# Epoch-wise adjacency build: PSUM evacuation in two parts per epoch, two stores per window, and their semaphores

A Trainium2 kernel in raw Bass, reviewed for correctness before it was run.

## The reference

~~~python
import numpy as np
import jax
import jax.numpy as jnp
def _softmax(x, axis=-1):
    return jax.nn.softmax(x, axis=axis)
def _gelu(x):
    return jax.nn.gelu(x, approximate=True)
def _silu(x):
    return jax.nn.silu(x)
def _sigmoid(x):
    return jax.nn.sigmoid(x)
def _layernorm(x, axis=-1, eps=1e-05):
    m = jnp.mean(x, axis=axis, keepdims=True)
    v = jnp.var(x, axis=axis, keepdims=True)
    return (x - m) / jnp.sqrt(v + eps)
def _scatter_add(tgt, idx, src, axis=0):
    return tgt.at[idx].add(src)
def _segment_sum(src, seg, n):
    return jax.ops.segment_sum(src, seg, n)
kernel_name = 'mk_gnn_preln_d4_gnn_r32_c1ab6c'
def setup_inputs(seed: int=0):
    np.random.seed(seed)
    _w = jnp.asarray
    def _rec_inputs():
        import jax
        import jax.numpy as jnp
        _gk = jax.random.key(seed)
        x = -0.0003713 + 1 * jax.random.normal(jax.random.fold_in(_gk, 1), (3125, 128), jnp.float32)
        _s = jax.random.randint(jax.random.fold_in(_gk, 2), (50000,), 0, 3125, jnp.int32)
        _d = jax.random.randint(jax.random.fold_in(_gk, 3), (50000,), 0, 3125, jnp.int32)
        _loop = jnp.arange(3125, dtype=jnp.int32)
        src = jnp.concatenate([_s, _d, _loop])
        dst = jnp.concatenate([_d, _s, _loop])
        _o = jnp.argsort(dst, stable=True)
        src = src[_o]
        dst = dst[_o]
        edge_type_8 = jax.random.randint(jax.random.fold_in(_gk, 13), (103125,), 0, 8, jnp.int32)
        return (x, src, dst, edge_type_8)
    x, src, dst, edge_type_8 = _rec_inputs()
    def _L0_gnn_setup():
        import jax, jax.numpy as jnp
        import numpy as np
        N_NODES = 3125
        N_EDGES = 50000
        D_IN = 128
        D_OUT = 128
        EPS = 1e-05
        key = jax.random.key(seed)
        ks = jax.random.split(key, 5)
        x = jax.random.normal(ks[0], (N_NODES, D_IN), dtype=jnp.float32)
        edge_index = jax.random.randint(ks[1], (2, N_EDGES), 0, N_NODES, dtype=jnp.int64)
        scale = 1.0 / np.sqrt(D_IN)
        W_root = jax.random.normal(ks[2], (D_IN, D_OUT), dtype=jnp.float32) * scale
        W_rel = jax.random.normal(ks[3], (D_IN, D_OUT), dtype=jnp.float32) * scale
        b_rel = jax.random.normal(ks[4], (D_OUT,), dtype=jnp.float32) * 0.01
        gamma = jnp.ones((D_OUT,), dtype=jnp.float32)
        beta = jnp.zeros((D_OUT,), dtype=jnp.float32)
        return {'x': x, 'edge_index': edge_index, 'W_root': W_root, 'W_rel': W_rel, 'b_rel': b_rel, 'gamma': gamma, 'beta': beta}
    _L0_gnn_all = _L0_gnn_setup()
    _L0_gnn_in = {k: v for k, v in _L0_gnn_all.items() if k in ('W_root', 'W_rel', 'b_rel', 'gamma', 'beta')}
    del _L0_gnn_all
    def _L1_gnn_setup():
        import jax, jax.numpy as jnp
        import numpy as np
        N_NODES = 50000
        N_EDGES = 25000
        D_IN = 128
        D_HID = 128
        key = jax.random.key(seed)
        ks = jax.random.split(key, 9)
        s_in = 1.0 / np.sqrt(D_IN)
        s_hid = 1.0 / np.sqrt(D_HID)
        return {'x': jax.random.normal(ks[0], (N_NODES, D_IN), dtype=jnp.float32), 'W_self0': jax.random.normal(ks[1], (D_HID, D_IN), dtype=jnp.float32) * s_in, 'W_neigh0': jax.random.normal(ks[2], (D_HID, D_IN), dtype=jnp.float32) * s_in, 'b0': jnp.zeros((D_HID,), dtype=jnp.float32), 'W_self1': jax.random.normal(ks[3], (D_HID, D_HID), dtype=jnp.float32) * s_hid, 'W_neigh1': jax.random.normal(ks[4], (D_HID, D_HID), dtype=jnp.float32) * s_hid, 'b1': jnp.zeros((D_HID,), dtype=jnp.float32), 'edge_src': jax.random.randint(ks[5], (N_EDGES,), 0, N_NODES, dtype=jnp.int32), 'edge_dst': jax.random.randint(ks[6], (N_EDGES,), 0, N_NODES, dtype=jnp.int32)}
    _L1_gnn_all = _L1_gnn_setup()
    _L1_gnn_in = {k: v for k, v in _L1_gnn_all.items() if k in ('W_self0', 'W_neigh0', 'b0', 'W_self1', 'W_neigh1', 'b1')}
    del _L1_gnn_all
    def _L2_gnn_setup():
        import jax, jax.numpy as jnp
        import numpy as np
        N, E, DIM, HEADS = (1250, 20000, 128, 8)
        HD = DIM // HEADS
        NEG_SLOPE = 0.2
        key = jax.random.key(seed)
        ks = jax.random.split(key, 10)
        s = 1.0 / np.sqrt(DIM)
        return {'x': jax.random.normal(ks[0], (N, DIM), dtype=jnp.float32), 'edge_index': jax.random.randint(ks[1], (2, E), 0, N, dtype=jnp.int64), 'W_src': jax.random.normal(ks[2], (DIM, DIM), dtype=jnp.float32) * s, 'b_src': jnp.zeros((DIM,), dtype=jnp.float32), 'W_dst': jax.random.normal(ks[3], (DIM, DIM), dtype=jnp.float32) * s, 'b_dst': jnp.zeros((DIM,), dtype=jnp.float32), 'att': jax.random.normal(ks[4], (HEADS, HD), dtype=jnp.float32) * (1.0 / np.sqrt(HD)), 'bias_out': jnp.zeros((DIM,), dtype=jnp.float32), 'ln_gamma': jnp.ones((DIM,), dtype=jnp.float32), 'ln_beta': jnp.zeros((DIM,), dtype=jnp.float32)}
    _L2_gnn_all = _L2_gnn_setup()
    _L2_gnn_in = {k: v for k, v in _L2_gnn_all.items() if k in ('W_src', 'b_src', 'W_dst', 'b_dst', 'att', 'bias_out', 'ln_gamma', 'ln_beta')}
    del _L2_gnn_all
    def _L3_gnn_setup():
        import jax, jax.numpy as jnp
        import numpy as np
        N_ENT = 3125
        def _rgcn_layer(x, W, SW, b, src, dst, rel):
            xt = jnp.einsum('nd,rde->rne', x, W)
            msg = xt[rel, src]
            agg = jax.ops.segment_sum(msg, dst, num_segments=x.shape[0])
            return jax.nn.relu(agg + x @ SW + b)
        key = jax.random.key(seed)
        ks = jax.random.split(key, 8)
        d, R, E = (128, 8, 18750)
        scale = 1.0 / np.sqrt(d)
        return {'entity_emb': jax.random.normal(ks[0], (N_ENT, d), dtype=jnp.float32), 'w1': jax.random.normal(ks[1], (R, d, d), dtype=jnp.float32) * scale, 'sl1': jax.random.normal(ks[2], (d, d), dtype=jnp.float32) * scale, 'b1': jnp.zeros((d,), dtype=jnp.float32), 'w2': jax.random.normal(ks[3], (R, d, d), dtype=jnp.float32) * scale, 'sl2': jax.random.normal(ks[4], (d, d), dtype=jnp.float32) * scale, 'b2': jnp.zeros((d,), dtype=jnp.float32), 'edge_index': jax.random.randint(ks[5], (2, E), 0, N_ENT, dtype=jnp.int64), 'edge_type': jax.random.randint(ks[6], (E,), 0, R, dtype=jnp.int64)}
    _L3_gnn_all = _L3_gnn_setup()
    _L3_gnn_in = {k: v for k, v in _L3_gnn_all.items() if k in ('w1', 'sl1', 'b1', 'w2', 'sl2', 'b2')}
    del _L3_gnn_all
    return {'x': x, 'src': src, 'dst': dst, 'edge_type_8': edge_type_8, 'L0_gnn_W_root': _L0_gnn_in['W_root'], 'L0_gnn_W_rel': _L0_gnn_in['W_rel'], 'L0_gnn_b_rel': _L0_gnn_in['b_rel'], 'L0_gnn_gamma': _L0_gnn_in['gamma'], 'L0_gnn_beta': _L0_gnn_in['beta'], 'L1_gnn_W_self0': _L1_gnn_in['W_self0'], 'L1_gnn_W_neigh0': _L1_gnn_in['W_neigh0'], 'L1_gnn_b0': _L1_gnn_in['b0'], 'L1_gnn_W_self1': _L1_gnn_in['W_self1'], 'L1_gnn_W_neigh1': _L1_gnn_in['W_neigh1'], 'L1_gnn_b1': _L1_gnn_in['b1'], 'L2_gnn_W_src': _L2_gnn_in['W_src'], 'L2_gnn_b_src': _L2_gnn_in['b_src'], 'L2_gnn_W_dst': _L2_gnn_in['W_dst'], 'L2_gnn_b_dst': _L2_gnn_in['b_dst'], 'L2_gnn_att': _L2_gnn_in['att'], 'L2_gnn_bias_out': _L2_gnn_in['bias_out'], 'L2_gnn_ln_gamma': _L2_gnn_in['ln_gamma'], 'L2_gnn_ln_beta': _L2_gnn_in['ln_beta'], 'L3_gnn_w1': _L3_gnn_in['w1'], 'L3_gnn_sl1': _L3_gnn_in['sl1'], 'L3_gnn_b1': _L3_gnn_in['b1'], 'L3_gnn_w2': _L3_gnn_in['w2'], 'L3_gnn_sl2': _L3_gnn_in['sl2'], 'L3_gnn_b2': _L3_gnn_in['b2']}
def reference(x, src, dst, edge_type_8, L0_gnn_W_root, L0_gnn_W_rel, L0_gnn_b_rel, L0_gnn_gamma, L0_gnn_beta, L1_gnn_W_self0, L1_gnn_W_neigh0, L1_gnn_b0, L1_gnn_W_self1, L1_gnn_W_neigh1, L1_gnn_b1, L2_gnn_W_src, L2_gnn_b_src, L2_gnn_W_dst, L2_gnn_b_dst, L2_gnn_att, L2_gnn_bias_out, L2_gnn_ln_gamma, L2_gnn_ln_beta, L3_gnn_w1, L3_gnn_sl1, L3_gnn_b1, L3_gnn_w2, L3_gnn_sl2, L3_gnn_b2):
    import jax
    import jax.numpy as jnp
    def _L0_gnn_ref(x, edge_index, W_root, W_rel, b_rel, gamma, beta):
        import jax, jax.numpy as jnp
        import numpy as np
        N_NODES = 3125
        N_EDGES = 50000
        D_IN = 128
        D_OUT = 128
        EPS = 1e-05
        src = edge_index[0]
        dst = edge_index[1]
        aggr = jax.ops.segment_sum(x[src], dst, num_segments=x.shape[0])
        h = aggr @ W_rel + b_rel + x @ W_root
        mean = jnp.mean(h, axis=0)
        var = jnp.mean(jnp.square(h - mean), axis=0)
        h_norm = (h - mean) * jax.lax.rsqrt(var + EPS) * gamma + beta
        return jax.nn.relu(h_norm)
    def _L1_gnn_ref(x, W_self0, W_neigh0, b0, W_self1, W_neigh1, b1, edge_src, edge_dst):
        import jax, jax.numpy as jnp
        import numpy as np
        N_NODES = 50000
        N_EDGES = 25000
        D_IN = 128
        D_HID = 128
        N = x.shape[0]
        deg = jax.ops.segment_sum(jnp.ones(edge_dst.shape, dtype=x.dtype), edge_dst, num_segments=N)
        inv_deg = (1.0 / jnp.maximum(deg, 1.0))[:, None]
        def sage_conv(h, W_self, W_neigh, b):
            agg = jax.ops.segment_sum(h[edge_src], edge_dst, num_segments=N) * inv_deg
            return h @ W_self.T + agg @ W_neigh.T + b
        h = jax.nn.relu(sage_conv(x, W_self0, W_neigh0, b0))
        h = sage_conv(h, W_self1, W_neigh1, b1)
        return h
    def _L2_gnn_ref(x, edge_index, W_src, b_src, W_dst, b_dst, att, bias_out, ln_gamma, ln_beta):
        import jax, jax.numpy as jnp
        import numpy as np
        N, E, DIM, HEADS = (1250, 20000, 128, 8)
        HD = DIM // HEADS
        NEG_SLOPE = 0.2
        n = x.shape[0]
        loops = jnp.arange(n, dtype=edge_index.dtype)
        src = jnp.concatenate([edge_index[0], loops])
        dst = jnp.concatenate([edge_index[1], loops])
        xs = (x @ W_src + b_src).reshape(n, HEADS, HD)
        xd = (x @ W_dst + b_dst).reshape(n, HEADS, HD)
        e = xs[src] + xd[dst]
        e = jnp.where(e >= 0, e, NEG_SLOPE * e)
        logits = jnp.einsum('ehc,hc->eh', e, att)
        m = jax.ops.segment_max(logits, dst, num_segments=n)
        ex = jnp.exp(logits - m[dst])
        denom = jax.ops.segment_sum(ex, dst, num_segments=n)
        alpha = ex / denom[dst]
        msg = xs[src] * alpha[:, :, None]
        out = jax.ops.segment_sum(msg, dst, num_segments=n)
        out = out.reshape(n, DIM) + bias_out
        h = out + x
        mu = jnp.mean(h, axis=-1, keepdims=True)
        var = jnp.var(h, axis=-1, keepdims=True)
        h = (h - mu) / jnp.sqrt(var + 1e-05) * ln_gamma + ln_beta
        return jax.nn.gelu(h, approximate=False)
    def _L3_gnn_ref(entity_emb, w1, sl1, b1, w2, sl2, b2, edge_index, edge_type):
        import jax, jax.numpy as jnp
        import numpy as np
        N_ENT = 3125
        def _rgcn_layer(x, W, SW, b, src, dst, rel):
            xt = jnp.einsum('nd,rde->rne', x, W)
            msg = xt[rel, src]
            agg = jax.ops.segment_sum(msg, dst, num_segments=x.shape[0])
            return jax.nn.relu(agg + x @ SW + b)
        src, dst = (edge_index[0], edge_index[1])
        x = _rgcn_layer(entity_emb, w1, sl1, b1, src, dst, edge_type)
        x = _rgcn_layer(x, w2, sl2, b2, src, dst, edge_type)
        return x
    edge_index = jnp.stack([src, dst])
    h = jnp.maximum(_layernorm(x, axis=-1), 0.0)
    x = x + _L0_gnn_ref(h, edge_index, L0_gnn_W_root, L0_gnn_W_rel, L0_gnn_b_rel, L0_gnn_gamma, L0_gnn_beta)
    h = jnp.maximum(_layernorm(x, axis=-1), 0.0)
    x = x + _L1_gnn_ref(h, L1_gnn_W_self0, L1_gnn_W_neigh0, L1_gnn_b0, L1_gnn_W_self1, L1_gnn_W_neigh1, L1_gnn_b1, src, dst)
    h = jnp.maximum(_layernorm(x, axis=-1), 0.0)
    x = x + _L2_gnn_ref(h, edge_index, L2_gnn_W_src, L2_gnn_b_src, L2_gnn_W_dst, L2_gnn_b_dst, L2_gnn_att, L2_gnn_bias_out, L2_gnn_ln_gamma, L2_gnn_ln_beta)
    h = jnp.maximum(_layernorm(x, axis=-1), 0.0)
    x = x + _L3_gnn_ref(h, L3_gnn_w1, L3_gnn_sl1, L3_gnn_b1, L3_gnn_w2, L3_gnn_sl2, L3_gnn_b2, edge_index, edge_type_8)
    return x
_drawn_inputs = setup_inputs
def setup_inputs(seed=0):
    import zlib
    import numpy as np
    out = dict(_drawn_inputs(seed))
    spreads = {'L0_gnn_gamma': (1.0, 0.2),
     'L0_gnn_beta': (0.0, 0.1),
     'L1_gnn_b0': (0.0, 0.1),
     'L1_gnn_b1': (0.0, 0.1),
     'L2_gnn_b_src': (0.0, 0.1),
     'L2_gnn_b_dst': (0.0, 2.0),
     'L2_gnn_bias_out': (0.0, 0.1),
     'L2_gnn_ln_gamma': (1.0, 0.2),
     'L2_gnn_ln_beta': (0.0, 0.1),
     'L3_gnn_b1': (0.0, 0.449),
     'L3_gnn_b2': (0.0, 2.0)}
    factors = {'L0_gnn_b_rel': 64.0, 'L2_gnn_W_dst': 26.407}
    for name, (base, spread) in spreads.items():
        noise = np.random.default_rng([zlib.crc32(name.encode()), seed]).standard_normal(out[name].shape)
        drawn = base * np.exp(spread * noise) if base else spread * noise
        out[name] = jnp.asarray(drawn.astype(out[name].dtype))
    for name, factor in factors.items():
        out[name] = (out[name] * factor).astype(out[name].dtype)
    return out
~~~

## The kernel before

This version passed the check below.

Parts that the change does not touch are left out, as marked.

~~~python
from contextlib import ExitStack
import concourse.bass as bass
from concourse import mybir
F32 = mybir.dt.float32
I32 = mybir.dt.int32
I16 = mybir.dt.int16
F16 = mybir.dt.float16
B16 = mybir.dt.bfloat16
ALU = mybir.AluOpType
ACT = mybir.ActivationFunctionType
AX = mybir.AxisListType
ENG = mybir.EngineType
P = 128
N = 3125
E = 103125
NT = -(-N // P)
NP = NT * P
LAST = N - (NT - 1) * P
ET = -(-E // P)
U = 13
IT = ET // U
PARTS = ((0, 3), (3, 6), (6, 9), (9, 11), (11, U))
W = 4096 + P
PAIRS = 33
PW = PAIRS * P
PIECES = 2 * ET
PT = U
RING = 3
SEG = 4 * P
R = 8
HEADS = 8
HD = P // HEADS
RW = P + HEADS
NCH = 8
CH = NP // NCH
EPS = 1e-5
BIG = 1e30
STRIDE = 512 - P
BANKS = 8
HALF = 12
SUMMED = -(-(N + ET) // P)
LAST_PAIR = [min(3 * j + 3 + -(-(ET - 1) // P) - 1, SUMMED - 1) for j in range(BANKS - 1)] + [SUMMED - 1]
assert all((n + 1) * P - (ET - 1) >= STRIDE * (j + 1) for j, n in enumerate(LAST_PAIR[:-1])) and STRIDE == 3 * P
TURN_AT = (6, 11, 14, 18, 22)
LAST_TILE = [(E - N + STRIDE * (j + 1) - 1) // P for j in range(BANKS - 1)] + [ET - 1]
LASTFIRST = NP - P
HI = NT
WD = 4
CELLS = HI * WD
KT = 7
STEPS_OF = 19
SLOTS = STEPS_OF + 1
EPOCHS = 84
MOMENTS_FROM, VARIANCE_AT, ROOT_AT, SHIFT_AT, RELU_FROM = 16, 42, 44, 48, 54
STEPS = EPOCHS * STEPS_OF
QUARTER = STEPS // 4
GROUP = 4
WORDS = SLOTS // 2
WINDOWS = EPOCHS // GROUP
SPANNED = GROUP * STEPS_OF + 1
CHUNK = 112
CHUNKS = 7
HALVED = 1
WITHIN = 8
EARLY_AT = 16
NORMED = (1, 3, 6)
DST = CHUNK * WD
BLOCKS = CHUNK * CHUNKS
assert (WINDOWS - 1) * GROUP * STEPS_OF - (ET - 1) >= CHUNK and GROUP * (4 + KT) <= RELU_FROM and RELU_FROM + NT <= EPOCHS
assert (EARLY_AT - 2) * GROUP * STEPS_OF - (ET - 1) >= CHUNK and SPANNED < CHUNK
assert EPOCHS % GROUP == 0 and STEPS % 4 == 0 and STEPS >= ET + BLOCKS - 1 and KT * P >= BLOCKS
BEGUN = ((0, 4), (0, KT), (0, KT), (0, KT))
HELD = ((0, 4), (0, KT), (0, KT), (3, KT))
SIGNED = 4
MIDDLE = N // 2
assert QUARTER <= 4 * P and 3 * QUARTER - (BLOCKS - 1) >= 3 * P and BLOCKS * WD - (BLOCKS - 1) > N - ET and MIDDLE < 1567
assert BLOCKS * WD >= N and SLOTS % 4 == 0 and SLOTS // 4 * CELLS <= 512
assert PIECES <= PT * P and N + ET + P - 1 <= PW and ET % U == 0 and ET * P >= E and CH * 4 <= 2048
class Lane:
    def __init__(self, eng, sem):
        self.eng, self.sem, self.n = eng, sem, 0
    def after(self, *marks):
        if self.n:
            self.eng.wait_ge(self.sem, self.n)
        for sem, n in marks:
            self.eng.wait_ge(sem, n)
        return self.eng
    def need(self, *marks):
        for sem, n in marks:
            self.eng.wait_ge(sem, n)
        return self.eng
    def did(self, ins):
        ins.then_inc(self.sem, 1)
        self.n += 1
        return (self.sem, self.n)
    def now(self):
        return (self.sem, self.n)
class Dma:
    def __init__(self, sem):
        self.sem, self.n = sem, 0
# ... lines 101 to 106 left out
def build(nc, a, out):
    with ExitStack() as ctx:
        def sem(name):
            return ctx.enter_context(nc.semaphore(name))
        def sb(name, shape, dt=F32):
            return ctx.enter_context(nc.sbuf_tensor(name, shape, dt))
        V = Lane(nc.vector, sem("s_dve"))
        A = Lane(nc.scalar, sem("s_act"))
        T = Lane(nc.tensor, sem("s_pe"))
        G = Lane(nc.gpsimd, sem("s_pool"))
# ... lines 117 to 120 left out
        START = 16
# ... lines 122 to 126 left out
        X = sb("X", [P, NT, P])
        H = sb("H", [P, NT, P])
        trio = sb("trio", [P, 3 * NP])
        HT = trio[:, 0:NP]
# ... lines 131 to 151 left out
        ones = sb("ones", [P, P])
        zeros = sb("zeros", [P, 512], F16)
        Wt = {n: sb("w_" + n, [P, P]) for n in ("L0_rel", "L0_root", "L1_s0", "L1_n0", "L1_s1", "L1_n1",
                                                "L3_sl1", "L3_sl2")}
# ... lines 156 to 167 left out
        sums = ctx.enter_context(nc.psum_tensor("sums", [P, BANKS * 512], F32))
        pb = [sums[:, i * 512:(i + 1) * 512] for i in range(BANKS)]
        bank = sums[:, :].rearrange("p (j c) -> p j c", c=512)
        def dram(name, shape, dt=F32):
            return nc.dram_tensor(name, shape, dt, kind="Internal").ap()
        adj = dram("adj", [P, (KT * P + SPANNED) * CELLS])
        xs_t, xd_t = dram("xs_t", [NP, RW]), dram("xd_t", [W, RW])
        rel_t = [dram(f"rel_table{j}", [R * NP, P]) for j in (0, 1)]
# ... lines 176 to 188 left out
        d0z = V.did(V.after().memset(d0[:, ET:ET + U + 1], 0))
        V.did(V.after().memset(zeros[:, :], 0.0))
        onz = V.did(V.after().memset(ones[:, :], 1.0))
        dense = ExitStack()
        def tmp(stack, name, shape, dt=F32):
            return stack.enter_context(nc.sbuf_tensor(name, shape, dt))
        ground = ExitStack()
        arena = tmp(ground, "chunk_and_window", [P, CHUNK * CELLS])
        los = tmp(dense, "edge_lo", [P, EPOCHS, STEPS_OF], F16)
        cells = tmp(dense, "edge_cell", [P, EPOCHS, SLOTS], F16)
        iota_lo = tmp(dense, "iota_lo", [P, P, STEPS_OF], F16)
        iota_cell = tmp(dense, "iota_cell", [P, CELLS, 2], F16)
# ... lines 201 to 206 left out
        regrow = tmp(dense, "regrow", [1, EPOCHS * WORDS], I32)
        epochrow = tmp(dense, "epochrow", [1, WINDOWS, 16], I32)
        windowrow = tmp(dense, "windowrow", [1, WINDOWS], I32)
        early = ExitStack()
        srow = arena[:, 0:KT * P].bitcast(I32).rearrange("p (k e) -> p k e", e=P)
# ... lines 212 to 235 left out
        odd = tmp(early, "odd_epochs", [EPOCHS, 1])
        joint = tmp(early, "epoch_steps", [EPOCHS, SLOTS + 2], F16)
        carried, begun_new = tmp(early, "carried_from", [EPOCHS, 1]), tmp(early, "block_is_new", [EPOCHS, 1])
        jr, turns = tmp(early, "step_slot", [EPOCHS, STEPS_OF]), tmp(early, "slot_bank", [EPOCHS, STEPS_OF])
# ... lines 240 to 266 left out
        def quarter(j):
            return slice(j * QUARTER, (j + 1) * QUARTER)
        V.did(V.after().memset(cells[:, :, STEPS_OF:SLOTS], 0.0))
        V.did(V.after(pio).tensor_copy(pid[:, :], pid_i[:, :]))
        V.did(V.after().tensor_scalar(first_d[:, :], pid[:, :], float(WD), None, ALU.mult))
# ... lines 272 to 279 left out
        blocked = V.did(V.after().memset(bs[:, :], 1.0))
        no_last = V.did(nc.vector.memset(joint[0:1, SLOTS:SLOTS + 2], 0.0))
        ios = A.did(A.after(sio).activation(iota_s[:, :], iota_si[:, :], ACT.Copy))
        A.did(A.after(io).activation(iota[:, :], iota_i[:, :], ACT.Copy))
        A.did(A.after(cio).activation(iota_cell[:, :, :], iota_ci[:, :].unsqueeze(2).to_broadcast([P, CELLS, 2]), ACT.Copy))
        A.need(s_dlast.now(), bef)
        for g in range(SIGNED):
            at = (KT - SIGNED + g) * ET
            signed = A.did(nc.scalar.activation(lower[:, at:at + ET], dlast[:, :], ACT.Sign, bias=before_d[:, g:g + 1],
                                                scale=-1.0, accum_out=starts[:, KT - SIGNED + g:KT - SIGNED + g + 1]))
        A.need(s_tabin.now())
        centred = A.did(nc.scalar.activation(digits[:, 1], drow[:, :, :], ACT.Copy, bias=-float(MIDDLE)))
        A.did(A.after().activation(iota_lo[:, :, :], iota[:, :].unsqueeze(2).to_broadcast([P, P, STEPS_OF]), ACT.Copy))
        V.after(s_dlast.now())
        for g in range(KT - SIGNED):
# ... lines 295 to 386 left out
        LO, CELL = P * STEPS_OF // 2, SLOTS * CELLS // 2
# ... lines 388 to 398 left out
        for j in range(4):
# ... lines 400 to 419 left out
            if j == 1:
# ... lines 421 to 437 left out
                stepped = V.did(V.after().scalar_tensor_tensor(
                    out=steprow[:, 0:STEPS_OF], in0=turns[:, :], scalar=float(512 - SLOTS // 4 * CELLS), in1=jr[:, :],
                    op0=ALU.mult, op1=ALU.add))
                b0w = b0[:, :].rearrange("p (w g) -> p w g", g=GROUP)
                V.did(nc.vector.tensor_scalar(b0[:, :], steps_of[:, :, 0], -1.0, float(CELLS), ALU.add, ALU.mult))
                V.did(V.after().tensor_copy(windowrow[:, :], b0w[:, :, 0]))
                windowed = V.did(V.after().tensor_tensor(epochrow[0:1, :, 0:GROUP], b0w,
                                                         b0w[:, :, 0:1].to_broadcast([1, WINDOWS, GROUP]), ALU.subtract))
        s_regs = Dma(sem("s_register_row"))
        nc.sync.wait_ge(*stepped)
# ... lines 448 to 454 left out
        for j, n in enumerate(raw):
            A.did(nc.scalar.activation(Wt[n][:, :], pb[4][:, j * P:(j + 1) * P], ACT.Copy))
        wt_ready = A.now()
        last_evac = {b: wt_ready for b in (4, 5, 6, 7)}
# ... lines 459 to 484 left out
        def cols_of(arr, tiles):
            return arr[:, tiles[0] * P:(tiles[-1] + 1) * P]
        def to(dst, view, func=ACT.Copy):
            def evac(ps, tiles, m):
                A.need(m)
# ... lines 490 to 495 left out
        def plus_row(dst, row, then=None):
            def evac(ps, tiles, m):
# ... lines 498 to 500 left out
                m = V.did(nc.vector.tensor_tensor(dst[:, tiles[0]:tiles[-1] + 1, :],
                                                  ps.rearrange("p (t d) -> p t d", d=w), rb, ALU.add))
                return then(tiles, m) if then else m
            return evac
        def plus_own(ps, tiles, m):
# ... lines 506 to 533 left out
        def relu_tiles(tiles, dst=H):
# ... lines 535 to 537 left out
            return m
        def turn_tiles(tiles, m, on_vector=True, src=H):
            b = 4 + rot[0] % 4
            rot[0] += 1
# ... lines 542 to 544 left out
            if on_vector:
                V.need(m)
                last_evac[b] = V.did(nc.vector.tensor_copy(cols_of(HT, tiles), pb[b][:, 0:len(tiles) * P]))
            else:
                A.need(m)
                last_evac[b] = A.did(nc.scalar.activation(cols_of(HT, tiles), pb[b][:, 0:len(tiles) * P], ACT.Copy))
            return last_evac[b]
        def relu_and_turn(lo, hi, joined):
# ... lines 553 to 559 left out
        def slot(t):
            return (rows if t % (2 * U) < U else win)[:, t % U, :]
        def slot_sem(t):
            return (s_row if t % (2 * U) < U else s_odd)[t % U]
        def round_hots(i):
            return (hot, pbc)[i % 2]
        def zeros_into_banks(start, stop):
            for j in range(BANKS):
                w = 1 if stop else 512
                m = nc.tensor.matmul(pb[j][:, 0:w], zeros[:, 0:P], zeros[:, 0:w], start=start, stop=stop)
            return T.did(m)
        def clear_banks():
            T.need(A.now(), V.now())
            return zeros_into_banks(start=True, stop=False)
        def sum_in_banks(table, index, ready, at_close):
            hots0, summed0 = cnt[hots_n], cnt[summed_n]
            got0 = {s: cnt[s] for s in (*s_row, *s_odd)}
            def gather_rows_of_tiles():
                nc.gpsimd.wait_ge(*tabled)
                nc.gpsimd.wait_ge(*ready)
                for t in range(ET):
                    if t % U == 0:
                        nc.gpsimd.wait_ge(summed_n, summed0 + max(0, t - U) // U)
                    nc.gpsimd.indirect_dma_start(
                        slot(t), None, table[:, :],
                        bass.IndirectOffsetOnAxis(ap=index[:, t:t + 1], axis=0)).then_inc(slot_sem(t), 16)
            def compare_rounds():
                nc.vector.wait_ge(summed_n, summed0)
# ... lines 588 to 599 left out
            def add_tiles():
                nc.tensor.wait_ge(*placed)
                place = places(0)
                for i in range(IT):
                    nc.tensor.wait_ge(hots_n, hots0 + i + 1)
                    for k in range(U):
                        t = i * U + k
                        nc.tensor.wait_ge(slot_sem(t), got0[slot_sem(t)] + 16 * (t // (2 * U) + 1))
                        added = nc.tensor.matmul(sums[:, bass.ds(place[k], P)], slot(t), round_hots(i)[:, k, :],
                                                 start=False, stop=False)
                        if k == U - 1:
                            added.then_inc(summed_n, 1)
                        if t in LAST_TILE:
                            j = LAST_TILE.index(t)
                            closed = T.did(nc.tensor.matmul(pb[j][:, 0:1], zeros[:, 0:P], zeros[:, 0:1],
                                                            start=False, stop=True))
                            at_close(j, closed, (summed_n, summed0 + (t + 1) // U))
                    if i < IT - 1:
# ... lines 618 to 625 left out
        def own_into_banks(w):
            clear_banks()
            for j in range(BANKS):
                lo = j * STRIDE
                n = STRIDE if j < BANKS - 1 else 512
                nc.tensor.matmul(pb[j][:, 0:n], Wt[w][:, :], HT[:, lo:lo + n], start=False, stop=False)
        def fold_bank(j, dst, relu=False, **bias):
            lo, own = j * STRIDE, P if j else 0
            end = STRIDE if j < BANKS - 1 else 512
            plain = ACT.Identity if bias else ACT.Copy
            m = A.did(nc.scalar.activation(dst[:, lo + own:lo + end], pb[j][:, own:end], ACT.Relu if relu else plain, **bias))
            if j < BANKS - 1:
                m = A.did(nc.scalar.activation(dst[:, lo + STRIDE:lo + 512], pb[j][:, STRIDE:512], plain, **bias))
            if j:
                head = dst[:, lo:lo + P]
                m = V.did(V.after(m).tensor_tensor(head, head, pb[j][:, 0:P], ALU.add))
                if relu:
                    m = V.did(V.after().tensor_scalar(head, head, 0.0, None, ALU.max))
            return m
        def tiles_of_bank(j):
            return list(range(3 * j, 3 * j + 3 if j < BANKS - 1 else NT))
        def turn_bank(j, src, folded, add):
            T.need(folded[j])
            tiles = tiles_of_bank(j)
            for i, t in enumerate(tiles):
                m = T.did(nc.tensor.transpose(pb[j][:, i * P:(i + 1) * P], src[:, t * P:(t + 1) * P], ident[:, :]))
            last_evac[j] = add(pb[j][:, 0:len(tiles) * P], tiles, m)
            return tiles
        early.close()
        build = ExitStack()
        filled = [tmp(build, "adj_window", [P, (SPANNED + 1) * CELLS]), arena[:, 0:(SPANNED + 1) * CELLS]]
        G.need(V.now(), T.now(), A.now())
        wiped = [G.did(nc.gpsimd.memset(filled[j][:, SLOTS * CELLS * (1 - j):], 0.0)) for j in (0, 1)]
        G.need(copied)
        G.did(G.after().memset(seg[:, :, 1, 0:1], 1.0))
        G.did(G.after().tensor_tensor(seg[:, :, 1, 1:P], dstf[:, :, 1:P], dstf[:, :, 0:P - 1], ALU.subtract))
        G.did(G.after().tensor_scalar(seg[:, :, 0, :], seg[:, :, 1, :], 1.0, -BIG, ALU.min, ALU.mult))
        G.did(G.after().tensor_scalar(seg[:, :, 1, :], seg[:, :, 1, :], 1.0, -1.0, ALU.min, ALU.mult))
        G.did(G.after().tensor_scalar(seg[:, :, 2, :], seg[:, :, 1, :], 1.0, None, ALU.add))
        G.did(G.after().memset(seg[:, :, 1, P - 1:P], -BIG))
        G.did(G.after().tensor_copy(seg[:, :, 1, 0:P - 1], seg[:, :, 0, 1:P]))
        G.did(G.after().tensor_tensor(twice, twice, dstf, ALU.subtract))
        G.did(G.after().tensor_scalar(twice, twice, 1.0, 1.0, ALU.min, ALU.add))
        relled = G.did(G.after().tensor_tensor(relf, dstf[:, :, :],
                                               dstf[:, :, 0:1].to_broadcast([P, KT, P]), ALU.subtract))
        s_seg = Dma(sem("s_segments"))
        s_adj = sem("s_adj_stored")
        root_n = sem("s_first_root")
        s_held = [Dma(sem("s_chunk0")), Dma(sem("s_chunk1"))]
        held = [None, arena[:, :].rearrange("p (b h w) -> p b h w", h=HI, w=WD)]
        first_norm = {}
        def compare_epochs():
            V.after(lod[3])
            for e in range(1, EPOCHS):
                if e == MOMENTS_FROM:
                    V.need(s_x.now())
                if e > 1:
                    nc.vector.wait_ge(estep_n, e - 1)
                compare_epoch(e)
                if MOMENTS_FROM <= e < MOMENTS_FROM + NT:
                    tile_moments(X, [e - MOMENTS_FROM])
                if e == VARIANCE_AT:
                    first_norm["variance"] = rows_variance(0, NT)
                if e == SHIFT_AT:
                    first_norm["shift"] = rows_shift(0, NT, (root_n, 1))
        def places_of(words):
            loaded = nc.values_load_multi_w_load_instructions(
                words, engines=(ENG.PE,), min_val=0, max_val=0x7fffffff,
                skip_runtime_bounds_check_because="two places made on the chip from counts")[1]
            places = []
            for v in loaded:
                places += [v % 0x10000, v // 0x10000]
            return [nc.s_assert_within(v, 0, SPANNED * CELLS if k % SLOTS == STEPS_OF else 4096 - CELLS,
                                       skip_runtime_bounds_check_because="made on the chip") for k, v in enumerate(places)]
        def places_of_epochs(first, stop):
            places = places_of(regrow[0:1, first * WORDS:stop * WORDS])
            return {e: places[(e - first) * SLOTS:(e - first + 1) * SLOTS] for e in range(first, stop)}
        def count_edges():
            T.need(stepped)
            place = {0: places_of(stepwords[0:1, 0:WORDS])}
            T.need(celled[3], A.now())
            for e in range(EPOCHS):
                half = sums[:, (e % 2) * 2048:(e % 2 + 1) * 2048]
                if e > 1:
                    nc.tensor.wait_ge(eout_n, e - 1)
                for j in range(4):
                    lo, n = (j * 512 + 511, 1) if e > 1 else (j * 512, 512)
                    nc.tensor.matmul(half[:, lo:lo + n], zeros[:, 0:P], zeros[:, 0:n], start=True, stop=False)
                nc.tensor.wait_ge(ehot_n, e + 1)
                places = place.pop(e)
                for k in range(STEPS_OF):
                    if k % 2 == 0:
                        for v in places[k:min(k + 2, STEPS_OF)]:
                            nc.tensor.compute_val(v * 4 + 33554432)
                    m = nc.tensor.matmul(sums[:, bass.ds(places[k], CELLS)], hot_lo[e % 2][:, :, k], hot_cell[e % 2][:, k // 2, :, k % 2],
                                         start=False, stop=False)
                m.then_inc(estep_n, 1)
                for j in range(1 if e else 0, 4):
                    m = nc.tensor.matmul(half[:, j * 512 + 511:j * 512 + 512], zeros[:, 0:P], zeros[:, 0:1], start=False, stop=True)
                if e == 0:
                    T.need(regged)
                    place.update(places_of_epochs(0, 2))
                    place.update(places_of_epochs(2, GROUP))
                if e:
                    nc.tensor.wait_ge(eout_n, e)
                    if e == 1:
                        T.need(*wiped)
                    m = nc.tensor.matmul(half[:, 0:CELLS], ident[:, :],
                                     filled[(e - 1) // GROUP % 2][:, bass.ds(places[STEPS_OF], CELLS)],
                                     start=False, stop=True)
                m.then_inc(ebuilt_n, 1)
                if e + 1 < EPOCHS and e % GROUP == GROUP - 1:
                    place.update(places_of_epochs(e + 1, e + 3))
                    place.update(places_of_epochs(e + 3, e + 5))
        def move_out():
            A.need(windowed, celled[3])
            for w in range(WINDOWS):
                at = nc.values_load_multi_w_load_instructions(
                    epochrow[0:1, w, 0:GROUP], engines=(ENG.Activation,), min_val=0,
                    max_val=(SPANNED - SLOTS) * CELLS, skip_runtime_bounds_check_because="made on the chip from counts")[1]
                if w == 1:
                    nc.scalar.wait_ge(*wiped[1])
                elif w:
                    nc.scalar.wait_ge(s_adj, 16 * (w - 1))
                for g in range(GROUP):
                    e = w * GROUP + g
                    if e == 1:
                        nc.scalar.wait_ge(*wiped[0])
                    nc.scalar.wait_ge(ebuilt_n, e + 1)
                    if e:
                        nc.scalar.wait_ge(eout_n, e)
                    nc.scalar.activation(
                        filled[w % 2][:, bass.ds(at[g], SLOTS * CELLS)].rearrange("p (a c) -> p a c", a=4),
                        bank[:, (e % 2) * 4:(e % 2) * 4 + 4, 0:SLOTS // 4 * CELLS], ACT.Copy).then_inc(eout_n, 1)
                    if e == ROOT_AT:
                        A.need(first_norm["variance"])
                        nc.scalar.activation(st["sd"][:, :], st["var"][:, :], ACT.Sqrt).then_inc(root_n, 1)
                    if e == RELU_FROM:
                        A.need(first_norm["shift"], s_seg.now())
                    if RELU_FROM <= e < RELU_FROM + NT:
                        first_norm["rows"] = relu_tiles([e - RELU_FROM])
        def store_windows():
            nc.sync.wait_ge(*windowed)
            for w in range(WINDOWS):
                first = nc.sync.value_load(windowrow[0:1, w:w + 1], min_val=0, max_val=KT * P * CELLS)
                if w == WINDOWS - 1:
                    nc.sync.wait_ge(s_adj, 16 * w)
                    nc.sync.wait_ge(ebuilt_n, GROUP * w + 1)
                    load_blocks(0, 1, 0, SPANNED + 1)
                nc.sync.wait_ge(eout_n, GROUP * (w + 1))
                if w:
                    nc.sync.wait_ge(s_adj, 16 * w)
                nc.sync.dma_start(adj[:, bass.ds(first, SPANNED * CELLS)], filled[w % 2][:, 0:SPANNED * CELLS]).then_inc(s_adj, 16)
                if w == EARLY_AT:
                    load_blocks(0, 1, SPANNED + 1, CHUNK)
                if w == 3:
                    nc.sync.wait_ge(*relled)
                if 3 <= w < 3 + KT:
                    rows = slice((w - 3) * P, (w - 2) * P)
                    s_seg.did(nc.sync.dma_start(rel_tile[rows, :], relf[:, w - 3, :]))
                    s_seg.did(nc.sync.dma_start(seg_tile[rows, 3 * P:SEG], twice[:, w - 3, :]))
                    s_seg.did(nc.sync.dma_start(seg_tile[rows, 0:3 * P], seg[:, w - 3, :, :].rearrange("p a e -> p (a e)")))
        def load_blocks(c, b, lo, hi):
            s_held[b].did(nc.sync.dma_start(held[b][:, lo:hi, :, :].rearrange("p b h w -> p (b h w)"),
                                            adj[:, (c * CHUNK + lo) * CELLS:(c * CHUNK + hi) * CELLS]))
        def load_chunk(c, b, *marks):
            for mark in marks:
                nc.sync.wait_ge(*mark)
            s_held[b].did(nc.sync.dma_start(held[b][:, :, :, :].rearrange("p b h w -> p (b h w)"),
                                            adj[:, c * CHUNK * CELLS:(c + 1) * CHUNK * CELLS]))
        store_windows()
        compare_epochs()
        count_edges()
        move_out()
        T.need((ebuilt_n, EPOCHS), (eout_n, EPOCHS))
        A.need((eout_n, EPOCHS))
        V.need((estep_n, EPOCHS), (eout_n, EPOCHS))
        build.close()
        dense.close()
        dense = ExitStack()
        AT = tmp(dense, "sumsT", [P, NP])
        held[0] = tmp(dense, "adj_chunk", [P, CHUNK, HI, WD])
        dsum = B1T[:, NP - DST:NP].rearrange("p (b w) -> p b w", w=WD)
        nc.sync.wait_ge(s_adj, 16 * WINDOWS)
        nc.sync.wait_ge(eout_n, EPOCHS)
        nc.sync.wait_ge(ehot_n, EPOCHS)
        nc.sync.wait_ge(ebuilt_n, EPOCHS)
        A.need(s_seg.now())
        s_half = Dma(sem("s_half_chunk"))
        def parts_of_chunk(c, b):
            half = CHUNK // 2
            return ((0, half, s_half.now() if c == HALVED else s_held[b].now()), (half, CHUNK, s_held[b].now()))
        def aggregate(order, first, tables, drained, evict, beside=None, after=None, begun={}, within=None):
            for n, c in enumerate(order):
                b = (first + n) % 2
                T.need(drained[n % 2])
                ps = pb[n % 2][:, 0:DST]
                for lo, stop, loaded in parts_of_chunk(c, b) if beside and c == HALVED else ((0, CHUNK, s_held[b].now()),):
                    T.need(loaded)
                    for hi in range(HI):
                        if n == 0 and hi in begun:
                            T.need(begun[hi])
                        if within and n == len(order) - 1 and hi == WITHIN:
                            within()
                        m = nc.tensor.matmul(ps[:, lo * WD:stop * WD].rearrange("p (b w) -> p b w", w=WD), tables[:, hi, :],
                                             held[b][:, lo:stop, hi, :], start=(hi == 0), stop=(hi == HI - 1))
                m = T.did(m)
                extra = beside(c, b) if beside else m
                if n + 2 < len(order):
                    load_chunk(order[n + 2], b, m, extra)
                drained[n % 2] = evict(c, ps, m)
                if after:
                    after(n)
            return drained
        def dst_of(t, c):
            return t[:, c * DST:(c + 1) * DST]
        def keep(c, ps, m):
            A.need(m)
            return A.did(nc.scalar.activation(dst_of(AT, c), ps, ACT.Copy))
        def keep_mean(c, ps, m):
            V.need(m)
            return V.did(nc.vector.tensor_tensor(dst_of(AT, c), ps, dst_of(invdeg, c), ALU.mult))
        part = B1T[:, 0:CHUNK // 2 * 12 * WD].rearrange("p (b h w) -> p b h w", h=12, w=WD)
        def degrees(c, b):
# ... lines 850 to 859 left out
            t = T.did(nc.tensor.matmul(pb[2][:, 0:DST], ones[:, :], B1T[:, NP - DST:NP],
                                       start=True, stop=True))
            V.did(V.after(t).tensor_scalar(dst_of(invdeg, c), pb[2][:, 0:DST], 1.0, None, ALU.max))
            V.did(V.after().reciprocal(dst_of(invdeg, c), dst_of(invdeg, c)))
            return m
        s_half.did(nc.sync.dma_start(held[0][:, 0:CHUNK // 2, :, :].rearrange("p b h w -> p (b h w)"),
                                     adj[:, HALVED * CHUNK * CELLS:(2 * HALVED + 1) * CHUNK // 2 * CELLS]))
        load_blocks(HALVED, 0, CHUNK // 2, CHUNK)
        V.did(V.after().memset(AT[:, BLOCKS * WD:NP], 0.0))
# ... lines 869 to 907 left out
        def count_tiles(n, g):
            compare = ALU.is_le if n == "begun" else ALU.is_lt
            V.did(V.after().tensor_tensor(under, edge_of[n].unsqueeze(1).to_broadcast([P, 3, ET]),
                                          paircol[:, 3 * g:3 * g + 3].unsqueeze(2).to_broadcast([P, 3, ET]), compare))
# ... lines 912 to 927 left out
        for c in range(NCH):
            b = 4 + c % 4
            T.need(last_evac[b])
            s = slice(c * CH, (c + 1) * CH)
            nc.tensor.matmul(pb[b][:, 0:CH], Wt["L0_rel"][:, :], AT[:, s], start=True, stop=False)
            m = T.did(nc.tensor.matmul(pb[b][:, 0:CH], Wt["L0_root"][:, :], HT[:, s], start=False, stop=True))
            A.need(m)
            last_evac[b] = A.did(nc.scalar.activation(B1T[:, s], pb[b][:, 0:CH], ACT.Identity,
# ... lines 936 to 954 left out
        for n, tiles in enumerate(fours):
            b = (4, 5, 6, 7, 2, 3)[n % 6]
            T.need(columns[n], *([last_evac[b]] if b in last_evac else []))
            for j, t in enumerate(tiles):
                m = T.did(nc.tensor.transpose(pb[b][:, j * P:(j + 1) * P], HT[:, t * P:(t + 1) * P], ident[:, :]))
# ... lines 960 to 988 left out
        def products(tiles, neighbours, own):
# ... lines 990 to 992 left out
            for j, t in enumerate(tiles):
                nc.tensor.matmul(pb[b][:, j * P:(j + 1) * P], AT[:, t * P:(t + 1) * P], Wt[neighbours][:, :],
                                 start=True, stop=False)
                m = T.did(nc.tensor.matmul(pb[b][:, j * P:(j + 1) * P], HT[:, t * P:(t + 1) * P], Wt[own][:, :],
                                           start=False, stop=True))
            return b, m
        T.need(mean)
        V.need(T.now())
        done = []
        for g in range(0, NT + 4, 4):
# ... lines 1003 to 1007 left out
            if g:
                turn_tiles(*done[g // 4 - 1], on_vector=False)
        V.did(V.after(T.now()).tensor_tensor(X[:, :, :], X[:, :, :],
                                             bfull["L1_b1"][:, :].unsqueeze(1).to_broadcast([P, NT, P]), ALU.add))
# ... lines 1012 to 1037 left out
        varied = rows_variance(21, NT)
        turned = [turn_tiles(row_groups[n], rowed[n], on_vector=False, src=kept_rows) for n in (0, 1)]
        root = A.did(A.after(varied).activation(st["sd"][:, 21:NT], st["var"][:, 21:NT], ACT.Sqrt))
        A.need(rows_shift(21, NT, root))
# ... lines 1042 to 1046 left out
        HOTS = (RING + 2) * U * RW
# ... lines 1048 to 1055 left out
        KH = U * HEADS
# ... lines 1057 to 1121 left out
        KEPT = (512 - P) // U
        QUART = U * P // 4
# ... lines 1124 to 1141 left out
        STORED = (0, 16, 32, 48, 56, IT)
        NPARTS = len(PARTS)
        def gather_round_rows():
            nc.gpsimd.wait_ge(*s_src.now())
            for r in range(IT):
                if r >= RING:
                    nc.gpsimd.wait_ge(msg_n, r - RING + 1)
                for c, (lo, hi) in enumerate(PARTS):
                    for k in range(lo, hi):
                        t = r * U + k
                        nc.gpsimd.indirect_dma_start(
                            rows[r % RING][:, k * RW:(k + 1) * RW], None, xs_t[:, :],
                            bass.IndirectOffsetOnAxis(ap=srcs[:, t:t + 1], axis=0)).then_inc(s_rows[r % RING][c], 16)
        def load_round(r):
            first = nc.values_load_multi_w_load_instructions(
# ... lines 1157 to 1164 left out
            for k in range(U):
                nc.sync.dma_start(win[r % 2][:, k * RW:(k + 1) * RW], xd_t[bass.ds(first[k], P), :]).then_inc(s_win[r % 2], 16)
            if r > 1:
                nc.sync.wait_ge(flag_n, r - 1)
# ... lines 1169 to 1201 left out
        def spread_rels(r, j):
# ... lines 1203 to 1207 left out
            nc.tensor.matmul(spread, onerow[:, :], relrow[:, q % 3, j % 2 * QUART:(j % 2 + 1) * QUART],
                             start=True, stop=True).then_inc(spread_n, 1)
        def spread_flags(r):
            nc.tensor.wait_ge(s_flag[r % 2], 16 * (r // 2 + 1))
            nc.tensor.matmul(pb[5][0:KH, 0:SEG], heads[:, :, :].rearrange("k h j -> k (h j)"), flags[:, r % 2, :],
                             start=True, stop=True).then_inc(flag_n, 1)
        def turn_logits(r):
            nc.tensor.wait_ge(lg_n, NPARTS * (r + 1))
            nc.tensor.matmul(pb[4][0:KH, 0:P], line[:, :], ident[:, :], start=True, stop=False)
            nc.tensor.matmul(pb[4][0:KH, 0:P], lgs[:, :], ident[:, :], start=False, stop=True).then_inc(lt_n, 1)
        def add_edges():
            T.need(reled, wiped)
# ... lines 1220 to 1266 left out
        def positive_part(r, c):
# ... lines 1268 to 1274 left out
            nc.scalar.activation(rl[:, c, 0:(hi - lo) * P].rearrange("p (k d) -> p k d", d=P), ev[:, :, 0:P],
                                 ACT.Relu, scale=0.8).then_inc(rl_n, 1)
        def put_sums(r, c, at):
            lo, hi = PARTS[c]
            q = NPARTS * r + c
            nc.scalar.wait_ge(num_n, q + 1)
            for k in range(lo, hi):
                if r or k:
                    nc.scalar.wait_ge(out_n, r * U + k)
                nc.scalar.activation(pairs[:, bass.ds(at[k], P)], pb[6 + q % 2][:, (k - lo) * P:(k - lo + 1) * P],
                                     ACT.Copy).then_inc(out_n, 1)
        def move_rounds():
            A.need(wiped)
            positive_part(0, 0)
            positive_part(0, 1)
            for r in range(IT + 1):
# ... lines 1291 to 1294 left out
                if r < IT:
                    nc.scalar.wait_ge(flag_n, r + 1)
                    nc.scalar.activation(firsts[:, :], pb[5][0:KH, 0:P], ACT.Copy).then_inc(first_n, 1)
                    for c in range(2, NPARTS):
                        positive_part(r, c)
# ... lines 1300 to 1680 left out
def kernel(**inputs):
# ... lines 1682 to 1694 left out
    arrays = {
# ... lines 1696 to 1699 left out
        "piece_dst": np.tile(np.stack([runs[j * P:j * P + P + 2] for j in range(PT)]), (HEADS, 1)),
# ... lines 1701 to 1707 left out
    aps = {n: nc.dram_tensor("in_" + n, v.shape, mybir.dt.from_np(v.dtype), kind="ExternalInput").ap()
           for n, v in arrays.items()}
    out = nc.dram_tensor("out", (N, P), F32, kind="ExternalOutput").ap()
# ... lines 1711 to 1714 left out
~~~

## The change

The adjacency counts of one epoch fill four PSUM banks, but only the first bank depends on the block carried over from the epoch before. The change lets the Scalar engine copy banks 1 to 3 out once the epoch's steps are closed, while TensorE still adds the carry into bank 0, and then copies bank 0. Each window goes to DRAM as a rear store and a front store with their own semaphores, so a window's rear can start before the previous window's front has landed. Every epoch now opens its banks by writing zeros over all 512 columns.

~~~diff
--- before.py
+++ after.py
@@ -57,8 +57,9 @@
 GROUP = 4
 WORDS = SLOTS // 2
 WINDOWS = EPOCHS // GROUP
 SPANNED = GROUP * STEPS_OF + 1
+FRONT = (SPANNED + 1) // 2
 CHUNK = 112
 CHUNKS = 7
 HALVED = 1
 WITHIN = 8
@@ -668,9 +669,10 @@
         G.did(G.after().tensor_scalar(twice, twice, 1.0, 1.0, ALU.min, ALU.add))
         relled = G.did(G.after().tensor_tensor(relf, dstf[:, :, :],
                                                dstf[:, :, 0:1].to_broadcast([P, KT, P]), ALU.subtract))
         s_seg = Dma(sem("s_segments"))
-        s_adj = sem("s_adj_stored")
+        eclosed_n = sem("s_epoch_rear_closed")
+        s_adj, s_rear = sem("s_front_blocks_stored"), sem("s_rear_blocks_stored")
         root_n = sem("s_first_root")
         s_held = [Dma(sem("s_chunk0")), Dma(sem("s_chunk1"))]
         held = [None, arena[:, :].rearrange("p (b h w) -> p b h w", h=HI, w=WD)]
         first_norm = {}
@@ -706,11 +708,11 @@
             T.need(celled[3], A.now())
             for e in range(EPOCHS):
                 half = sums[:, (e % 2) * 2048:(e % 2 + 1) * 2048]
                 if e > 1:
-                    nc.tensor.wait_ge(eout_n, e - 1)
+                    nc.tensor.wait_ge(eout_n, 2 * (e - 1))
                 for j in range(4):
-                    lo, n = (j * 512 + 511, 1) if e > 1 else (j * 512, 512)
+                    lo, n = j * 512, 512
                     nc.tensor.matmul(half[:, lo:lo + n], zeros[:, 0:P], zeros[:, 0:n], start=True, stop=False)
                 nc.tensor.wait_ge(ehot_n, e + 1)
                 places = place.pop(e)
                 for k in range(STEPS_OF):
@@ -719,16 +721,18 @@
                             nc.tensor.compute_val(v * 4 + 33554432)
                     m = nc.tensor.matmul(sums[:, bass.ds(places[k], CELLS)], hot_lo[e % 2][:, :, k], hot_cell[e % 2][:, k // 2, :, k % 2],
                                          start=False, stop=False)
                 m.then_inc(estep_n, 1)
-                for j in range(1 if e else 0, 4):
+                for j in range(1, 4):
                     m = nc.tensor.matmul(half[:, j * 512 + 511:j * 512 + 512], zeros[:, 0:P], zeros[:, 0:1], start=False, stop=True)
+                m.then_inc(eclosed_n, 1)
                 if e == 0:
+                    m = nc.tensor.matmul(half[:, 511:512], zeros[:, 0:P], zeros[:, 0:1], start=False, stop=True)
                     T.need(regged)
                     place.update(places_of_epochs(0, 2))
                     place.update(places_of_epochs(2, GROUP))
                 if e:
-                    nc.tensor.wait_ge(eout_n, e)
+                    nc.tensor.wait_ge(eout_n, 2 * e)
                     if e == 1:
                         T.need(*wiped)
                     m = nc.tensor.matmul(half[:, 0:CELLS], ident[:, :],
                                      filled[(e - 1) // GROUP % 2][:, bass.ds(places[STEPS_OF], CELLS)],
@@ -746,18 +750,23 @@
                 if w == 1:
                     nc.scalar.wait_ge(*wiped[1])
                 elif w:
                     nc.scalar.wait_ge(s_adj, 16 * (w - 1))
+                    nc.scalar.wait_ge(s_rear, 16 * (w - 1))
                 for g in range(GROUP):
                     e = w * GROUP + g
                     if e == 1:
                         nc.scalar.wait_ge(*wiped[0])
+                    slots = SLOTS // 4 * CELLS
+                    nc.scalar.wait_ge(eclosed_n, e + 1)
+                    if e:
+                        nc.scalar.wait_ge(eout_n, 2 * e)
+                    nc.scalar.activation(
+                        filled[w % 2][:, bass.ds(at[g] + slots, 3 * slots)].rearrange("p (a c) -> p a c", a=3),
+                        bank[:, (e % 2) * 4 + 1:(e % 2) * 4 + 4, 0:slots], ACT.Copy).then_inc(eout_n, 1)
                     nc.scalar.wait_ge(ebuilt_n, e + 1)
-                    if e:
-                        nc.scalar.wait_ge(eout_n, e)
-                    nc.scalar.activation(
-                        filled[w % 2][:, bass.ds(at[g], SLOTS * CELLS)].rearrange("p (a c) -> p a c", a=4),
-                        bank[:, (e % 2) * 4:(e % 2) * 4 + 4, 0:SLOTS // 4 * CELLS], ACT.Copy).then_inc(eout_n, 1)
+                    nc.scalar.activation(filled[w % 2][:, bass.ds(at[g], slots)],
+                                         bank[:, (e % 2) * 4, 0:slots], ACT.Copy).then_inc(eout_n, 1)
                     if e == ROOT_AT:
                         A.need(first_norm["variance"])
                         nc.scalar.activation(st["sd"][:, :], st["var"][:, :], ACT.Sqrt).then_inc(root_n, 1)
                     if e == RELU_FROM:
@@ -769,14 +778,16 @@
             for w in range(WINDOWS):
                 first = nc.sync.value_load(windowrow[0:1, w:w + 1], min_val=0, max_val=KT * P * CELLS)
                 if w == WINDOWS - 1:
                     nc.sync.wait_ge(s_adj, 16 * w)
+                    nc.sync.wait_ge(s_rear, 16 * w)
                     nc.sync.wait_ge(ebuilt_n, GROUP * w + 1)
                     load_blocks(0, 1, 0, SPANNED + 1)
-                nc.sync.wait_ge(eout_n, GROUP * (w + 1))
-                if w:
-                    nc.sync.wait_ge(s_adj, 16 * w)
-                nc.sync.dma_start(adj[:, bass.ds(first, SPANNED * CELLS)], filled[w % 2][:, 0:SPANNED * CELLS]).then_inc(s_adj, 16)
+                nc.sync.wait_ge(eout_n, 2 * GROUP * (w + 1))
+                for stored, lo, hi in ((s_rear, FRONT * CELLS, SPANNED * CELLS), (s_adj, 0, FRONT * CELLS)):
+                    if w:
+                        nc.sync.wait_ge(stored, 16 * w)
+                    nc.sync.dma_start(adj[:, bass.ds(first + lo, hi - lo)], filled[w % 2][:, lo:hi]).then_inc(stored, 16)
                 if w == EARLY_AT:
                     load_blocks(0, 1, SPANNED + 1, CHUNK)
                 if w == 3:
                     nc.sync.wait_ge(*relled)
@@ -796,19 +807,20 @@
         store_windows()
         compare_epochs()
         count_edges()
         move_out()
-        T.need((ebuilt_n, EPOCHS), (eout_n, EPOCHS))
-        A.need((eout_n, EPOCHS))
-        V.need((estep_n, EPOCHS), (eout_n, EPOCHS))
+        T.need((ebuilt_n, EPOCHS), (eout_n, 2 * EPOCHS))
+        A.need((eout_n, 2 * EPOCHS))
+        V.need((estep_n, EPOCHS), (eout_n, 2 * EPOCHS))
         build.close()
         dense.close()
         dense = ExitStack()
         AT = tmp(dense, "sumsT", [P, NP])
         held[0] = tmp(dense, "adj_chunk", [P, CHUNK, HI, WD])
         dsum = B1T[:, NP - DST:NP].rearrange("p (b w) -> p b w", w=WD)
         nc.sync.wait_ge(s_adj, 16 * WINDOWS)
-        nc.sync.wait_ge(eout_n, EPOCHS)
+        nc.sync.wait_ge(s_rear, 16 * WINDOWS)
+        nc.sync.wait_ge(eout_n, 2 * EPOCHS)
         nc.sync.wait_ge(ehot_n, EPOCHS)
         nc.sync.wait_ge(ebuilt_n, EPOCHS)
         A.need(s_seg.now())
         s_half = Dma(sem("s_half_chunk"))
~~~

## The check

The check is the build for the chip, then a run in the instruction-level simulator with its race detector on. The run must end, and the outputs must be finite and agree with the reference within bounds. The ways it can end:

A. it passes
B. a data race: two accesses to the same memory (SBUF, PSUM or DRAM) that nothing orders, a PSUM bank conflict among them
C. a semaphore race: a wait that different increments can meet, or an increment or clear that is not ordered with a wait and can change what the wait sees
D. deadlock or hang: instructions wait on each other for ever, whether the build finds the cycle, the simulator stops, or the run times out
E. NaN or inf turns up in an output or on the way
F. wrong values: finite, but they differ from the reference by more than the check allows
G. a read of memory that was never written or still holds another tile's data, or an access out of bounds
H. the build refuses the kernel: no space, an operand or instruction that the hardware rules do not allow, or a check of the builder such as low-precision accumulation
I. the chip stops the program with an error

## The review, before the run

Sizes: `CELLS`=100, `SLOTS`=20, so `slots`=500. `SPANNED`=77, `FRONT`=39, 84 epochs, 21 windows.

**Early rear copy against the carry read (most delicate).** The rear copy of epoch e writes `at[g]+500` to `at[g]+2000` while the carry matmul may be reading `filled[(e-1)//GROUP % 2]` at `places[STEPS_OF]`.
- Inside one window the carried block should be the epoch's own first block, `at[g]` to `at[g]+100`, or the zero block at 7700. The table is built in omitted lines, but the 0..`SPANNED*CELLS` bound and the extra block in `filled` fit this.
- The rear ends at 5700+2000=7700 at most, so it misses both.
- At g=0 the carry reads the other buffer.
- The front copy writes the carried block only after `ebuilt_n >= e+1`.

**`eout_n`, now two per epoch.** ACT increments it in the order rear, front.
- TensorE's reuse of a half waits for `2 * (e - 1)`, so both copies of epoch e-2 are done.
- The carry and the next rear wait for `2 * e`, so both copies of epoch e-1 are done.
- The store waits for `2 * GROUP * (w + 1)`, and the closing waits use `2 * EPOCHS`. All visible waits were doubled.

**`eclosed_n`.** It sits on the close of bank 3, after all 19 steps and the closes of banks 1 and 2. Matmuls complete in order, so banks 1–3 are final. `m` is rebound before `ebuilt_n` is attached, at e=0 by the separate bank-0 close and later by the carry.

**PSUM banks.** During the rear copy TensorE touches only bank 0 of that half. During the front copy it works in the other half. There is no common bank.

**Opening with 512 columns.** Epochs 0 and 1 already did this and were closed in the same ways. Zeros set the bits, and the steps add to zero. Unused slots now hold 0 instead of old counts, and the numbers are otherwise unchanged.

**DRAM stores.** Rear w covers blocks `first_w+39` to `first_w+77`, and it may fly beside front w-1, which ends before `first_{w-1}+39`. Window starts do not decrease, so these are disjoint.
- Rear w waits for rear w-1.
- Front w is issued after the `s_rear` wait and then waits for `s_adj`, so it lands on top of both older stores.
- The columns end at 89600+7700=97300, exactly the width of `adj`.

**DMA semaphores.** Each of `s_rear` and `s_adj` has at most one store in flight, because the queue waits for 16·w before the next. No partial count can satisfy an older wait.

**Reuse of `filled`.** ACT waits for `16 * (w - 1)` on both semaphores before window w, which covers both stores of window w-2. The load into the arena at w=20 waits for both at 320 and for `ebuilt_n >= 81`, so the last carry read from that buffer is over.

**Early load at w=16.** Windows 0–15 are fully stored by then. Windows 16 and later start at block 1216−805=411 or beyond, clear of 78–111.

**First epochs.** `adj_window` is wiped from column 2000, and epoch 0 writes only 0–2000. Rear 1 waits for `wiped[0]`, and window 1 for `wiped[1]`. In the old code `ebuilt_n` at e=0 sat on the same closing matmul, so reuse of the released early tiles has the same ordering.

**Cycles.** TensorE closes e without needing rear e. Rear e needs only e-1. Of the copies, the carry needs only those of e-1. Front e needs the carry. Sync needs finished epochs, and ACT needs the stores of two windows back. There is no cycle.

**Build.** `at[g] + slots` and `first + lo` are ordinary value expressions. The access patterns are [P,3,500] against [P,3,500] and [P,500] against [P,500]. Two more semaphores should fit.

**Least trust:** the carry place table, and any use of `eout_n` or `s_adj` in omitted lines. A wait left at the old count there would pass too early.

Chances: A 87, B 5, C 2, D 1, E 0.5, F 1.5, G 1, H 2, I 0.
Forecast: A.

## The result

The version passed the check. It also gave the right result on a Trainium2 chip.

## Which parts matter

Each of these was run through the same check:

- the change without its part at lines 723 to 730 (from `for j in range(1 if e else 0, 4):`) of the kernel before: deadlocked ("DeadlockException: Deadlock detected! / simulate(): machine quiescent with 17 timeline(s) still parked — deadlock: /   core 0 I-1639: parked on SemWait { wait: SyncWait { sync_type: semaphore, id: 143, ant_name: Some("s_epoch_out"), wait_mode: sem_ge_imm, wait_value: Some(1), wait_reg: None }, receive_overhead_ns: 12 }")
- the change without its part at lines 754 to 778 (from `nc.scalar.wait_ge(ebuilt_n, e + 1)`) of the kernel before: deadlocked ("DeadlockException: Deadlock detected! / simulate(): machine quiescent with 17 timeline(s) still parked — deadlock: /   core 0 I-1513: parked on SemWait { wait: SyncWait { sync_type: semaphore, id: 143, ant_name: Some("s_epoch_out"), wait_mode: sem_ge_imm, wait_value: Some(2), wait_reg: None }, receive_overhead_ns: 12 }")

## Why

**Two increments per epoch.** Each trip of `move_out` now adds one to `eout_n` for the rear copy and one for the front copy, in that order on one engine. So 2·e means that both copies of every epoch before e are done, and 2·e+1 adds the rear of e.
- TensorE waits for `2 * e` before the carry of epoch e and for `2 * (e - 1)` before it opens a half again.
- The store waits for `2 * GROUP * (w + 1)`, and the closing waits for `2 * EPOCHS`.

**Left-out part at lines 754 to 778.** The Scalar engine then adds only one per epoch, and the old single store returns with it, while TensorE keeps the doubled wait. In code order, TensorE at e=1 closes its banks and stands at `wait_ge(eout_n, 2 * e)`, which is 2. The Scalar engine has copied epoch 0 and now waits for `ebuilt_n` 2, whose increment sits on the carry matmul behind TensorE's wait. The printed wait on `s_epoch_out` with value 2 fits. That the waiter is TensorE is read from the code.

**Left-out part at lines 723 to 730.** This removes the only increment of `eclosed_n` and restores the old carry wait. The Scalar engine's first `wait_ge(eclosed_n, e + 1)`, at e=0, cannot pass, so `eout_n` stays 0. TensorE then stops at e=1 on the old wait for 1, the printed value.

**Early rear copy.** `m.then_inc(eclosed_n, 1)` is on the close of bank 3, behind all 19 steps and the closes of banks 1 and 2. Matmuls complete in program order, as the Trainium skill says (TensorE: Matmul & The Clock Gate), so banks 1 to 3 are final. TensorE has only bank 0 of that half left to write. Signalling from the last step instead would let the closes of column 511 run in banks being copied (not run).

**Carry against rear copy in SBUF.** The rear starts 500 columns past `at[g]` and ends at 5700+2000=7700 at most, short of the spare block at 7700. The carry needs both copies of epoch e-1. A wait for 2·e−1 would cover only that epoch's rear, and the carried block may lie in its front (not run).

**Stores.** Rear w may fly beside front w-1. The first begins at `first_w`+39 blocks and the second ends at `first_{w-1}`+39, so they are disjoint while window starts do not decrease. Front w can overlap rear w-1, but the `s_rear` wait for 16·w comes earlier in the same queue. Issuing the front first would lose that order (not run). With one semaphore for both, increments of one store could fill the count awaited for the other (not run).

**Buffer reuse.** Before window w the Scalar engine waits for `16 * (w - 1)` on both semaphores, which covers both stores of window w-2. Without the two lines the rear columns could be overwritten while still being read (not run).

**Not settled.** Both left-out runs break the handshake outright. They do not test the store order, the `s_rear` waits, the doubled closing waits, or whether the 512-column opening is needed. The carry place table is built in lines left out. No time is printed, so nothing shows a gain in speed.

## On a chip

The version also gave the right result on a Trainium2 chip, but that does not cover every timing of the rear copy beside TensorE's work in bank 0. The Trainium skill (PSUM — Partial Sum Buffer) says that collisions go by bank and quadrant, and that near the edge of an overlap reads can be wrong without an error. The bank separation in the code is therefore the stronger support.

## The review in hindsight

The forecast was right. The step that decided it was writing the order of increments down, "ACT increments it in the order rear, front", and then checking each visible wait against 2 per epoch. The run without lines 754 to 778 stops on exactly this count, at the wait for 2 in e=1. The run without lines 723 to 730 stops at the restored wait for 1, because nothing increments `eclosed_n`.

The review also placed `eclosed_n` on the close of bank 3 and saw that `m` is rebound before `ebuilt_n` is attached. The "Cycles" paragraph reaches the right conclusion, though it gives no semaphore values and its "Rear e needs only e-1" leaves out the close of epoch e and the stores of two windows back.

One step stayed conditional. That the carried block "should be the epoch's own first block" rests on a table built in lines left out, and the review said so. The clean run fits that reading.

## What to carry to other kernels

When one completion per trip becomes two, list every wait on that semaphore on every engine and recompute its value. Changing only one side stopped this kernel at its second epoch. When a consumer may start earlier, its new signal must not fire before the last instruction that writes the banks and quadrants it reads has completed, and the producer's remaining work must not touch those banks in those quadrants while they are read. Check also what the early consumer writes against what the producer still reads. When a store is split into parts that are awaited separately, give each in-flight part its own semaphore, because increments of two DMAs sharing one can meet each other's waits (the Trainium skill, DMA: Bandwidth & Descriptors).
